# A change to a kernel

A Trainium2 kernel in raw Bass. Each change is traced through the code before it is run; then its result is given, and at the end why.

## The inputs

From the reference program:

~~~python
kernel_name = 'mk_decoder_preln_d2_seqx_r8_f08f6e'
~~~

The reference program's inputs, by name, type and shape:

~~~text
x: float32 [8, 128, 128]
ctx_768: float32 [8, 77, 96]
L0_attn_Wq: float32 [128, 1024]
L0_attn_Wkv: float32 [128, 2048]
L0_attn_Wo: float32 [1024, 128]
L0_attn_bo: float32 [128]
L0_attn_rel_emb: float32 [32, 16]
L0_xattn_Wq: float32 [128, 128]
L0_xattn_bq: float32 [128]
L0_xattn_Wk: float32 [96, 128]
L0_xattn_bk: float32 [128]
L0_xattn_Wv: float32 [96, 128]
L0_xattn_bv: float32 [128]
L0_xattn_Wo: float32 [128, 128]
L0_xattn_bo: float32 [128]
L0_ffn_gate_w: float32 [16, 128]
L0_ffn_expert_bias: float32 [16]
L0_ffn_w_gate: float32 [16, 128, 128]
L0_ffn_w_up: float32 [16, 128, 128]
L0_ffn_w_down: float32 [16, 128, 128]
L0_ffn_shared_gate_w: float32 [128, 128]
L0_ffn_shared_up_w: float32 [128, 128]
L0_ffn_shared_down_w: float32 [128, 128]
L1_attn_Wqkv: float32 [128, 384]
L1_attn_bqkv: float32 [384]
L1_attn_Wout: float32 [128, 128]
L1_attn_bout: float32 [128]
L1_attn_gamma: float32 [128]
L1_attn_beta: float32 [128]
L1_attn_W1: float32 [128, 512]
L1_attn_b1: float32 [512]
L1_attn_W2: float32 [512, 128]
L1_attn_b2: float32 [128]
L1_xattn_Wq: float32 [128, 128]
L1_xattn_bq: float32 [128]
L1_xattn_Wk: float32 [96, 128]
L1_xattn_bk: float32 [128]
L1_xattn_Wv: float32 [96, 128]
L1_xattn_bv: float32 [128]
L1_xattn_Wo: float32 [128, 128]
L1_xattn_bo: float32 [128]
L1_ffn_Wg: float32 [128, 8]
L1_ffn_W1: float32 [8, 128, 512]
L1_ffn_b1: float32 [8, 512]
L1_ffn_W2: float32 [8, 512, 128]
L1_ffn_b2: float32 [8, 128]
~~~

## The kernel

This version passes the check below. Parts that the changes do not touch are left out, as marked.

~~~python
from contextlib import ExitStack
import numpy as np
import concourse.bass as bass
from concourse import mybir
F32 = mybir.dt.float32
BF16 = mybir.dt.bfloat16
F32R = mybir.dt.float32r
ALU = mybir.AluOpType
ACT = mybir.ActivationFunctionType
AX = mybir.AxisListType.X
P = 128
B = 8
T = B * P
PAIRS = B // 2
PT2 = 2 * P
H = 16
DH0 = 64
DH = P // H
NKV = 77
CKV = 96
E0 = 16
# ... lines 22 to 30 left out
NG = 4
HG = 4
VW = DH + 1
CLASSES = [(0, 2, 1, 0), (2, 4, 2, 256), (6, 4, 4, 512), (10, 4, 8, 640), (14, 2, 16, 704)]
KEYCOLS = sum(P // s for s in STRIDES)
BLOCKS = [(0, 128, 0, 1), (128, 128, 1, 1), (256, 128, 2, 2), (384, 128, 4, 2), (512, 128, 6, 4), (640, 80, 10, 6)]
def free(ap, dims):
    return bass.AP(tensor=ap.tensor, offset=ap.offset, ap=[list(ap.ap[0])] + [list(d) for d in dims])
def shape_constants():
    head = np.arange(P) // DH
    head_of = (head[:, None] == np.arange(H)[None, :]).astype(np.float32)
    own = np.zeros((P, H), np.float32)
    for _, rows, h0, nh in BLOCKS:
        at = 0
        for h in range(h0, h0 + nh):
            n = P // STRIDES[h]
            own[at:at + n, h] = 1.0
            at += n
        assert at == rows
    rel = np.arange(P - 1, -P, -1)
    n = -rel
    ret = (n < 0).astype(np.int32) * 16
    n = np.abs(n)
    large = 8 + (np.log(np.maximum(n, 1).astype(np.float32) / np.float32(8))
                 / np.float32(np.log(16.0)) * np.float32(8)).astype(np.int32)
    bucket = ret + np.where(n < 8, n, np.minimum(large, 15))
    hot = (np.arange(32)[:, None] == bucket[None, :]).astype(np.float32)
    hot = np.concatenate([hot, np.zeros((32, 1), np.float32)], 1)
    pick = np.zeros((CKV, E0, P), np.float32)
    for e in range(E0):
        pick[[e, 32 + e, 64 + e], e, :] = 1.0
    earlier = (np.arange(P)[:, None] < np.arange(P)[None, :]).astype(np.float32)
# ... lines 63 to 69 stand in the diff
        def sb(name, shape, dt=F32):
            return stack.enter_context(nc.sbuf_tensor(f"{tag}{name}", shape, dt))
        def ps(name, shape=(P, 512), dt=F32):
            return stack.enter_context(nc.psum_tensor(f"{tag}{name}", list(shape), dt))
        def sem(name):
            return stack.enter_context(nc.semaphore(f"{tag}{name}"))
        return sb, ps, sem
    sb, _, gsem = tools(ctx, "")
    x_all = sb("x_all", [P, B, P])
    xn_all = sb("xn_all", [P, B, P])
    xnT_all = sb("xnT_all", [P, T])
    consts = sb("consts", [P, 2 * P + 2 * H + E1 + HG])
    ident = consts[:, 0:P]
    earlier_f = consts[:, P:2 * P]
    head_of = consts[:, 2 * P:2 * P + H]
    own = consts[:, 2 * P + H:2 * P + 2 * H]
    rank = consts[:, 2 * P + 2 * H:2 * P + 2 * H + E1]
    head_in_group = consts[:, 2 * P + 2 * H + E1:]
# ... lines 88 to 94 left out
    wq_three = [sb(f"wq_three{l}", [P, 4, CKV]) for l in range(2)]
    pick = sb("pick", [CKV, E0, P], BF16)
# ... lines 97 to 99 left out
    gate_w = sb("gate_w", [P, E0])
    ebias = sb("ebias", [P, E0])
# ... lines 102 to 104 left out
    we_hi, we_lo = (sb(n, [P, E0 + 1, 3, P], F32R) for n in ("we_hi", "we_lo"))
    we_split = gsem("we_split")
    routing = {n: gsem(n) for n in ("logits_done", "x_hi_done", "x_lo_done", "split", "wT_turned", "wT_ready")}
    tables = (pick, ident_bf, earlier, ones, gate_w, ebias, wg, b2, x_done, routing)
# ... lines 109 to 120 left out
    HB = B // 2
    def norm_vector(dve, n):
# ... lines 123 to 131 left out
        for b in range(B):
            dve.wait_ge(rstd_done, 2 * n + b // HB + 1)
            dve.tensor_scalar(xn_all[:, b, :], x_all[:, b, :], mv[:, b, 0:1], rstd[:, b:b + 1],
                              ALU.subtract, ALU.mult).then_inc(normed, 1)
# ... lines 136 to 140 left out
    def norm_tensor(pe, n, turned, half=None):
        for b in range(B) if half is None else range(HB * half, HB * half + HB):
            pe.wait_ge(normed, B * n + b + 1)
            pe.transpose(turned[b // 4][:, P * (b % 4):P * (b % 4) + P], xn_all[:, b, :], ident).then_inc(turn_done, 1)
    def norm_scalar(act, n, turned, half=None):
        for j in range(2) if half is None else (half,):
            act.wait_ge(turn_done, B * n + 4 * j + 4)
            act.activation(xnT_all[:, 512 * j:512 * j + 512], turned[j], ACT.Copy).then_inc(copied, 1)
    def layer_norm(tag, loads=None):
        with ExitStack() as st:
# ... lines 151 to 155 left out
            if loads is not None:
# ... lines 157 to 171 left out
    def setup_and_bias(bias0, w0, ctx0):
        wq, wkv, wo = w0
        ctxT, wv = ctx0
        with ExitStack() as st:
# ... lines 176 to 180 left out
            hot = sb("hot", [32, 2 * P])
# ... lines 182 to 184 left out
            wk = sb("wk", [CKV, 2, P])
# ... lines 186 to 193 left out
            def _(sp):
                sp.dma_start(rel[:, :], a["L0_attn_rel_emb"]).then_inc(ld_rel, 16)
                sp.dma_start(hot[:, :], a["hot"]).then_inc(ld_rel, 16)
# ... lines 197 to 200 left out
                table = bass.AP(tensor=scratch.tensor, offset=0, ap=[[1, P], [2 * P, H], [1, P]])
# ... lines 202 to 207 left out
            def _(act):
                act.dma_start(ctxT[0:CKV, :], a["ctxT"]).then_inc(ld_ctx, 16)
                for l, tag in ((0, "L0_xattn_"), (1, "L1_xattn_")):
                    act.dma_start(wk[:, l, :], a[tag + "Wk"]).then_inc(ld_ctx, 16)
                    act.dma_start(wv[0:CKV, P * l:P * l + P], a[tag + "Wv"]).then_inc(ld_ctx, 16)
                act.dma_start(consts[:, :], a["consts"]).then_inc(ld_ctx, 16)
                act.dma_start(cols[:, :], a["cols"]).then_inc(ld_ctx, 16)
                act.wait_ge(rel_mm, 1)
                act.activation(relT[:, :], p_rel[:, :], ACT.Copy).then_inc(rel_out, 1)
# ... lines 217 to 225 left out
            def _(pe):
                pe.wait_ge(ld_rel, 32)
                pe.matmul(p_rel[:, :], rel[:, :], hot[:, :], start=True, stop=True).then_inc(rel_mm, 1)
                pe.wait_ge(ld_ctx, 16 * 7)
                for l in range(2):
                    for j in range(2):
                        if (l, j) == (1, 1):
                            norm_tensor(pe, 0, p_x)
                        pe.matmul(p_k[2 * l + j][:, 0:4 * NKV], wk[:, l, :], ctxT[0:CKV, 4 * NKV * j:4 * NKV * (j + 1)],
                                  start=True, stop=True).then_inc(k_mm, 1)
            @block.vector
            def _(dve):
                for l in range(2):
                    dve.memset(vx[l][:, :, :, DH], 1.0).then_inc(ones_set, 1)
                dve.memset(ctxT[CKV:CKV + 1, :], 1.0).then_inc(ones_set, 1)
# ... lines 241 to 243 left out
                dve.tensor_copy(bias0[:, :, :], free(reversed0[:, 0, P - 1:P], [[P, H], [-1, P]])).then_inc(bias_out, 1)
# ... lines 245 to 250 left out
    def attention0(bias0, w0, ctx0, setup_sems):
# ... lines 252 to 256 left out
        WIDE = NG * DH0
        TURN, VALUE, OUT = 3, 4, 5
        with ExitStack() as st:
# ... lines 260 to 282 left out
            tb = [ps(f"turn{j}", (P, NG, P)) for j in range(2)]
            ob = ps("pv", (P, 4, P))
# ... lines 285 to 293 left out
            def rest_loads(sp):
                sp.dma_start(wo[:, :, :], a["L0_attn_Wo"].rearrange("(c p) n -> p c n", p=P)).then_inc(ld_rest, 16)
                n = 1
                for l, tag in ((0, "L0_xattn_"), (1, "L1_xattn_")):
# ... lines 298 to 301 left out
                    sp.dma_start(wv[CKV:CKV + 1, P * l:P * l + P], a[tag + "bv"].rearrange("(o n) -> o n", o=1)).then_inc(
# ... lines 303 to 309 left out
            def raw_part(what, hg):
                at = slice(WIDE * hg, WIDE * hg + WIDE)
# ... lines 312 to 315 left out
            def _(pe):
# ... lines 317 to 357 left out
                for n in range(G + OUT):
                    f, b = divmod(n, 2)
                    if n < G:
# ... lines 361 to 363 left out
                        for h in range(NG):
                            row = slice(DH0 * (h % 2), DH0 * (h % 2) + DH0)
                            at = slice(P * b, P * b + P)
                            mm = pe.matmul(score[h % 2][:, h // 2, :], qT[f % 2][row, h // 2, at],
                                           kT[f % 2][row, h // 2, at], start=True, stop=True)
                            if h >= 2:
                                mm.then_inc(S["scores_done"], 1)
# ... lines 371 to 413 left out
            def _(act):
                def fill_out(f, what):
# ... lines 416 to 418 left out
                    if what < 2:
                        if f >= 2:
                            act.wait_ge(S["scores_done"], 2 * (2 * f - 2))
                        dst = (qT, kT)[what][f % 2][:, :, :].rearrange("p c t -> p (c t)")
                        act.activation(dst, bank, ACT.Copy, scale=SC if what == 0 else 1.0).then_inc(S["fill_out"], 1)
                    else:
                        if f >= 3:
                            act.wait_ge(S["pv_done"], 2 * (2 * f - 4))
                        act.activation(v[f % 3][:, :, :].rearrange("p b d -> p (b d)"), bank,
                                       ACT.Copy).then_inc(S["fill_out"], 1)
                def context_values_out(c):
                    act.wait_ge(S["cv_done"], c + 1)
                    bank = fb[c % 2][0:NKV, :].rearrange("p (j l h d) -> p j l h d", j=2, l=2, d=DH)
                    for l in range(2):
                        act.activation(vx[l][:, 2 * c:2 * c + 2, :, 0:DH], bank[:, :, l, :, :],
                                       ACT.Copy).then_inc(S["cv_out"], 1)
                def rows_high(i, pairs):
                    at = slice(PT2 * i, PT2 * (i + pairs))
                    act.activation(x_hi[:, at], xnT_all[:, at], ACT.Copy).then_inc(S["x_hi_out"], pairs)
# ... lines 438 to 440 left out
                for hg in range(2):
                    for what in range(3):
                        act.activation(part(w_hi, what, hg), raw_part(what, hg), ACT.Copy).then_inc(S["w_hi_out"], 1)
# ... lines 444 to 446 left out
                for n in range(G + VALUE):
                    t = n - TURN
                    if 0 <= t < G:
# ... lines 450 to 452 left out
                        act.activation(pT[t % 2][:, :, :], tb[t % 2][:, :, :], ACT.Copy).then_inc(S["turned_out"], 1)
# ... lines 454 to 469 left out
            def _(dve):
                def rows_low(i, pairs):
                    at = slice(PT2 * i, PT2 * (i + pairs))
# ... lines 473 to 481 left out
                for n in range(G + OUT + 1):
                    if n < G:
                        hg = (n // 2) % 4
                        dve.wait_ge(S["scores_done"], 2 * n + 2)
# ... lines 486 to 519 left out
            def _(sp):
                rest_loads(sp)
                sp.dma_start(gate_w[:, :], a["gate_wT"]).then_inc(S["ld"], 16)
                sp.dma_start(ebias[:, :], a["L0_ffn_expert_bias"].rearrange("(o n) -> o n", o=1).to_broadcast(
                    [P, E0])).then_inc(S["ld"], 16)
                sp.dma_start(wg[:, :], a["L1_ffn_Wg"]).then_inc(S["ld"], 16)
                sp.dma_start(b2[:, :], a["L1_ffn_b2"]).then_inc(S["ld"], 16)
# ... lines 527 to 549 left out
                sp.wait_ge(S["ld"], 64)
# ... lines 551 to 553 left out
            def _(pool):
                def split_late(k):
                    hg, what = 2 + k // 3, k % 3
                    hi, lo, full = part(w_hi, what, hg), part(w_lo, what, hg), raw_part(what, hg)
                    pool.tensor_tensor(hi, full, free(one[:, :], [[0, WIDE]]), ALU.mult).then_inc(S["w_hi_late"], 1)
                    pool.wait_ge(S["w_hi_late"], k + 1)
                    pool.tensor_tensor(lo, full, hi.bitcast(F32), ALU.subtract).then_inc(S["w_lo_late"], 1)
                def split_keys(l):
# ... lines 562 to 564 left out
                    pool.tensor_tensor(k_hi[:, :], whole, free(one[:, :], [[0, B * NKV]]), ALU.mult).then_inc(S["k_split"], 1)
# ... lines 566 to 568 left out
                def key_block(n):
# ... lines 570 to 576 left out
                    pool.tensor_tensor(blk[which][:, j, :].rearrange("p (h k) -> p h k", h=HG),
                                       free((k_hi, k_lo)[which][:, NKV * b:NKV * b + NKV].bitcast(F32), [[0, HG], [1, NKV]]),
                                       free(head_in_group, [[1, HG], [0, NKV]]),
                                       ALU.mult).then_inc(S[("blk_hi_done", "blk_lo_done")[which]], 1)
                def split_expert(e):
                    hi, lo = (k[:, e, :, :].rearrange("p k m -> p (k m)") for k in (we_hi, we_lo))
                    pool.wait_ge(S[f"landed{e % 2}"], 16 * (e // 2 + 1))
                    pool.tensor_tensor(hi, raw[e % 2][:, :], free(one[:, :], [[0, 3 * P]]), ALU.mult).then_inc(we_split, 1)
# ... lines 585 to 591 left out
                for n in range(G):
                    pool.wait_ge(S["recip_done"], n + 1)
                    pool.tensor_tensor(p[n % 4][:, :, :], p[n % 4][:, :, :], free(r[:, n % 4, :], [[1, NG], [0, P]]),
                                       ALU.mult).then_inc(S["normed"], 1)
# ... lines 596 to 602 left out
                    if n == 2:
                        pool.memset(ones[:, :], 1.0).then_inc(S["cast"], 1)
                        pool.tensor_copy(earlier[:, :], earlier_f).then_inc(S["cast"], 1)
                        pool.tensor_copy(ident_bf[:, :], ident).then_inc(S["cast"], 1)
# ... lines 607 to 611 left out
    def cross_attention(l, loads=None, past_sems=()):
# ... lines 613 to 617 left out
        with ExitStack() as st:
            sb, ps, sem = tools(st, f"x{l}_")
            LATER = T - PT2
# ... lines 621 to 632 left out
            tb = ps("turn", (P, 2, 512))
            ob = ps("pv", (P, 4 * P))
# ... lines 635 to 664 left out
            def later_part(j):
                at = slice(0, PT2) if j == 0 else slice(PT2, LATER)
# ... lines 667 to 672 left out
            def _(sp):
                def keys(b):
# ... lines 675 to 677 left out
                for j in range(2):
                    at, to = later_part(j)
                    landed = S[f"qs_landed{j}"]
                    for part, (src, out) in enumerate(((q_hi, "q_hi_out"), (q_hi, "q_hi_out"), (q_lo, "q_lo_out"))):
                        sp.wait_ge(S[out], since[out] + j + 1)
                        for g in range(4):
                            sp.dma_start(qs[32 * part:32 * part + 32, g, to].bitcast(F32),
                                         src[32 * g:32 * g + 32, at].bitcast(F32)).then_inc(landed, 16)
# ... lines 686 to 690 left out
                for b in range(KEYS, B):
                    sp.wait_ge(S["scores_done"], since["scores_done"] + 2 * (b - KEYS) + 2)
                    keys(b)
            @block.tensor
            def _(pe):
# ... lines 696 to 707 left out
                for n in range(2 * SLOTS + 5):
# ... lines 709 to 732 left out
                    if n < STEPS:
# ... lines 734 to 742 left out
                        mm.then_inc(S["scores_done"], 1)
# ... lines 744 to 787 left out
            def _(act):
                act.preload_act_table(ACT.Exp)
                def first_high(g):
                    act.wait_ge(S["first_done"], since["first_done"] + g + 1)
                    act.activation(qs[:, g, 0:PT2], first_bank(g), ACT.Identity,
                                   bias=cols[0:CKV, 16 + 4 * l + g:17 + 4 * l + g]).then_inc(S["first_hi"], 1)
# ... lines 794 to 799 left out
                for j in range(2):
                    at, _ = later_part(j)
# ... lines 802 to 804 left out
                for n in range(2 * SLOTS + 5):
                    k, odd = divmod(n - 6, 2)
                    if not odd and 0 <= k < SLOTS:
                        act.wait_ge(S["slot_done"], since["slot_done"] + k + 1)
                        if k < B:
                            if k >= 2:
                                act.wait_ge(S["y_done"], since["y_done"] + k - 1)
                            act.activation(oT[k % 2][:, :], bk[:, 0:P], ACT.Copy).then_inc(S["oT_out"], 1)
                        if k >= 2:
                            act.activation(xnT_all[:, P * (k - 2):P * (k - 1)], bk[:, P:2 * P],
                                           ACT.Copy).then_inc(S["xT_out"], 1)
                    b = batch_at(n, 3)
                    if b is not None:
# ... lines 818 to 820 left out
                        act.activation(oS[b % 2][:, :], ob[:, :], ACT.Copy).then_inc(S["o_out"], 1)
                    k = n - 1
                    if 0 <= k < STEPS:
# ... lines 824 to 826 left out
                        act.activation(pT[k % 2][:, :, :], tb[0:NKV, :, :], ACT.Copy).then_inc(S["turned_out"], 1)
# ... lines 828 to 834 left out
            def _(dve):
# ... lines 836 to 843 left out
                def later_low(j):
                    at, _ = later_part(j)
# ... lines 846 to 851 left out
                for n in range(2 * B + 8):
# ... lines 853 to 860 left out
                    if n < STEPS:
                        dve.wait_ge(S["scores_done"], since["scores_done"] + n + 1)
# ... lines 863 to 895 left out
                    if b is not None:
                        dve.wait_ge(S["back_done"], since["back_done"] + b + 1)
                        dve.reciprocal(r[:, :], back[:, :, DH]).then_inc(S["recip_done"], 1)
# ... lines 899 to 901 left out
                        dve.tensor_tensor(o[b % 2][:, :].rearrange("p (h d) -> p h d", d=DH), back[:, :, 0:DH],
                                          free(r[:, 0:1], [[1, H], [0, DH]]), ALU.mult).then_inc(S["normed"], 1)
            @block.gpsimd
            def _(pool):
# ... lines 906 to 909 left out
                for n in range(2 * B + 8):
# ... lines 911 to 916 left out
                    if b is not None:
# ... lines 918 to 921 left out
                        pool.tensor_scalar(xn_all[:, b, :], x_all[:, b, :], mv[:, b, 0:1], rstd[:, b:b + 1],
                                           ALU.subtract, ALU.mult).then_inc(S["xn_done"], 1)
# ... lines 924 to 945 left out
def split_weights(dve, comb, experts, parts, rest, split, before=0):
# ... lines 947 to 957 left out
def mixture0(nc, tools, spread, x_all, xnT_all, consts, tables, w_hi, w_lo, w_split):
    ident = consts[:, 0:P]
    _, _, _, _, gate_w, ebias, _, _, _, routing = tables
    HALF = T // 2
    HB = B // 2
# ... lines 963 to 969 left out
    with ExitStack() as st:
        sb, ps, sem = tools(st, "e0_")
        x_hi, x_lo = (sb(n, [P, T], F32R) for n in ("x_hi", "x_lo"))
        scores, sel, left, mask, comb = (sb(n, [P, B, E0]) for n in ("scores", "sel", "left", "mask", "comb"))
# ... lines 974 to 988 left out
        S = {n: sem(n) for n in names} | routing
# ... lines 990 to 1009 left out
        def _(pe):
# ... lines 1011 to 1028 left out
            def combine_turned(half):
# ... lines 1030 to 1034 left out
                for b in range(HB):
                    mm = pe.transpose(rb[0:E0, P * b:P * b + P], comb[:, HB * half + b, :], ident)
                mm.then_inc(S["wT_turned"], 1)
            def y_turned(half):
# ... lines 1039 to 1042 left out
                for b in range(HB):
                    mm = pe.transpose(rb[:, P * b:P * b + P], yT[half][:, P * b:P * b + P], ident)
                mm.then_inc(S["turn_done"], 1)
            for b in range(B):
                mm = pe.matmul(logits[:, b, :], xnT_all[:, P * b:P * b + P], gate_w[:, :], start=True, stop=True)
            mm.then_inc(S["logits_done"], 1)
            pe.wait_ge(w_split, 2 * (E0 + 1))
# ... lines 1050 to 1062 left out
        def _(act):
            def high_part(u):
# ... lines 1065 to 1067 left out
                act.activation(h_hi[u % 2][:, :], h[u % 2][:, :], ACT.Copy).then_inc(S["hi_done"], 1)
            def combine_out(half):
                part = slice(HALF * half, HALF * half + HALF)
                act.wait_ge(S["wT_turned"], half + 1)
                act.activation(wT[:, part], rb[0:E0, :], ACT.Copy).then_inc(S["wT_ready"], 1)
            def y_out(half):
                act.wait_ge(S["y_done"], LAST_OF[half] + 1)
                act.activation(yT[half][:, :], yb[half][:, :], ACT.Copy).then_inc(S["yT_out"], 1)
            act.wait_ge(S["logits_done"], 1)
            act.activation(scores[:, :, :], logits, ACT.Sigmoid).then_inc(S["scored"], 1)
            for half in range(2):
                part = slice(HALF * half, HALF * half + HALF)
                act.activation(x_hi[:, part], xnT_all[:, part], ACT.Copy).then_inc(S["x_hi_done"], 1)
# ... lines 1081 to 1097 left out
        def _(pool):
            for u in range(ROUTED, N):
# ... lines 1100 to 1104 left out
                pool.tensor_tensor(gc[k % 2][:, :], g[u % 2][:, :], c[k % NC][:, :], ALU.mult).then_inc(S["weighted"], 1)
        @block.vector
        def _(dve):
            for half in range(2):
                part = slice(HALF * half, HALF * half + HALF)
                dve.wait_ge(S["x_hi_done"], half + 1)
                dve.tensor_tensor(x_lo[:, part], xnT_all[:, part], x_hi[:, part].bitcast(F32),
# ... lines 1112 to 1118 left out
            def route(half):
                mine = range(HB * half, HB * half + HB)
                at = slice(HB * half, HB * half + HB)
                own_values(dve.tensor_tensor(sel[:, at, :], scores[:, at, :], free(ebias[:, :], [[0, HB], [1, E0]]), ALU.add))
                own_values(*[dve.max(best[:, b, :], sel[:, b, :]) for b in mine])
                own_values(*[dve.match_replace(left[:, b, :], best[:, b, :], sel[:, b, :], LOWEST) for b in mine])
                own_values(dve.tensor_tensor(mask[:, at, :], left[:, at, :], sel[:, at, :], ALU.not_equal))
                own_values(dve.tensor_tensor(mask[:, at, :], mask[:, at, :], scores[:, at, :], ALU.mult))
                own_values(dve.tensor_reduce(total[:, at], mask[:, at, :], AX, ALU.add))
                own_values(dve.reciprocal(inv[:, at], total[:, at]))
                dve.scalar_tensor_tensor(out=comb[:, at, :], in0=mask[:, at, :], scalar=ROUTE_SCALE,
                                         in1=free(inv[:, HB * half:HB * half + 1], [[1, HB], [0, E0]]), op0=ALU.mult,
                                         op1=ALU.mult).then_inc(S["combined"], 1)
            def values(u):
# ... lines 1133 to 1141 left out
                dve.tensor_tensor(h[u % 2][:, :], ub[u % 3][:, :], by[:, :], ALU.mult).then_inc(S["made"], 1)
# ... lines 1143 to 1162 left out
def attention1(nc, a, tools, layer_norm, x_all, xn_all, xnT_all, consts, rows, cols, eps_pow, pick):
    bout, b2, gamma, beta = (rows[:, k, :] for k in (2, 3, 4, 5))
    ident = consts[:, 0:P]
    head_of = consts[:, 2 * P:2 * P + H]
    own = consts[:, 2 * P + H:2 * P + 2 * H]
    SC = float(DH) ** -0.5
    NF = FF // P
    SPLIT = 512
    GROUPS = [[c for c in CLASSES if c[3] < SPLIT], [c for c in CLASSES if c[3] >= SPLIT]]
    GBLOCKS = [[k for k in BLOCKS if k[0] < SPLIT], [k for k in BLOCKS if k[0] >= SPLIT]]
    WIDTH = [SPLIT, KEYCOLS - SPLIT]
    VALUES = [(0, 0, 2, 1, 1, 128, None), (0, 2, 4, 2, 2, 64, 0), (0, 6, 4, 4, 4, 32, 128), (0, 10, 4, 4, 8, 16, 256),
              (64, 14, 2, 2, 16, 8, 320)]
    XK = 336
    NGP = 4
    NSH = 2 * len(CLASSES)
    NTO = 6
    EVAC, TURN, PV, NORM = 1, 2, 3, 4
    HB = B // 2
    HT = HB * P
    def shifts(n):
        return len(CLASSES) * ((n + 1) // 2) + len(GROUPS[0]) * ((n + 1) % 2)
    def turns(n):
        return 3 * ((n + 1) // 2) + (n + 1) % 2
    with ExitStack() as top:
        sb, _, top_sem = tools(top, "a1_")
        wqkv = sb("wqkv", [P, 3 * P])
# ... lines 1190 to 1196 stand in the diff
        keys_or_relu = sb("keys_or_relu", [P, B * KEYCOLS])
        kb = keys_or_relu[:, :].rearrange("p (b k) -> p b k", b=B)
        vm = sb("vm", [P, B, H, DH + 1])
        s = [sb(f"s{j}", [P, SPLIT]) for j in range(4)]
        p = [sb(f"p{j}", [P, SPLIT]) for j in range(4)]
        pT = [sb(f"pT{j}", [P, 4, P]) for j in range(2)]
        m = sb("m", [P, 2, H])
        r = sb("r", [P, 2, H])
        o = sb("o", [P, B, P])
        oT = sb("oT", [P, T])
        y = sb("y", [P, B, P])
        hh = sb("hh", [P, B, P])
        hT = oT
        rl = keys_or_relu[:, 0:NF * T].rearrange("p (f t) -> p f t", f=NF)
        st6 = sb("st6", [P, B, 6])
        mv = sb("mv", [P, B, 2])
        var = sb("var", [P, B])
        rstd = sb("rstd", [P, B])
        ld = top_sem("ld")
        def loads(sp):
# ... lines 1217 to 1222 stand in the diff
            _, ps, sem = tools(st, "b1_")
            sbk = [ps(f"score{j}") for j in range(4)]
# ... lines 1225 to 1231 stand in the diff
            S = {n: sem(n) for n in names}
            pick_f = top.enter_context(nc.sbuf_tensor("b1_pick_f", [CKV, E0 * P], F32))
            block = st.enter_context(nc.Block())
            def pairs(engine, lag, body):
                body(0, True, range(NGP))
                with engine.Fori(1, PAIRS, 1) as i:
                    body(i, False, range(NGP))
                body(PAIRS, False, range(lag))
            def here(first, last, g):
                return (not first or g >= 0) and (not last or g < 0)
            @block.sync
            def _(sp):
# ... lines 1244 to 1261 stand in the diff
                    for n in steps:
                        if not last:
                            b, g = divmod(n, 2)
                            pe.wait_ge(S["kb_done"], NSH * i + shifts(n))
                            if g == 0:
                                pe.wait_ge(S["q_ready"], 2 * i + b + 1)
                            if not first:
                                pe.wait_ge(S["shifted"], NSH * i + shifts(n - 4))
                            else:
                                pe.wait_ge(S["qk_out"], 4)
                            pe.matmul(sbk[n][:, 0:WIDTH[g]], qs[b][:, :],
                                      kb[:, bass.ds(2 * i + b, 1), SPLIT * g:SPLIT * g + WIDTH[g]], start=True,
                                      stop=True).then_inc(S["scores_done"], 1)
                        k = n - TURN
                        if here(first, last, k):
                            g = k % 2
                            pe.wait_ge(S["exp_done"], NGP * i + k + 1)
                            if first and k < 2:
                                pe.wait_ge(S["v_out"], 6)
                            else:
                                pe.wait_ge(S["turned_out"], NTO * i + turns(k - 2))
                            for j, (col, n_rows, _, _) in enumerate(GBLOCKS[g]):
                                at = col - SPLIT * g
                                mm = pe.transpose(tb[g][0:n_rows, j, :], p[k % 4][:, at:at + n_rows], ident)
                            mm.then_inc(S["turn_done"], 1)
                        k = n - PV
                        if here(first, last, k):
# ... lines 1289 to 1292 left out
                            for j, (_, n_rows, h0, nh) in enumerate(GBLOCKS[g]):
                                mm = pe.matmul(ob[b % 2][:, h0:h0 + nh, :], pT[g][0:n_rows, j, :],
                                               vm[0:n_rows, bass.ds(2 * i + b, 1), h0:h0 + nh, :], start=True, stop=True)
                            mm.then_inc(S["pv_done"], 1)
                pairs(pe, PV, body)
                for b in range(B):
                    pe.wait_ge(S["normed"], b + 1)
                    pe.transpose(sbk[b // HB][:, P * (b % HB):P * (b % HB) + P], o[:, b, :], ident).then_inc(S["oT_done"], 1)
# ... lines 1301 to 1304 left out
                for h in range(2):
                    pe.wait_ge(S["h_ready"], h + 1)
                    for b in range(HB * h, HB * h + HB):
                        mm = pe.transpose(tb[h][:, b % HB, :], hh[:, b, :], ident)
                    mm.then_inc(S["hT_done"], 1)
                    pe.wait_ge(S["hT_out"], h + 1)
                    for f in range(NF):
                        if h == 1:
                            pe.wait_ge(S["relu_done"], f + 1)
                        pe.matmul(sbk[f][:, :], w1[:, P * f:P * f + P], hT[:, HT * h:HT * h + HT],
                                  start=True, stop=True).then_inc(S["up_done"], 1)
                for h in range(2):
                    for b in range(HB * h, HB * h + HB):
                        for f in range(NF):
                            pe.wait_ge(S["relu_done"], NF * h + f + 1)
                            mm = pe.matmul(pv[h][:, P * (b % HB):P * (b % HB) + P], rl[:, f, P * b:P * b + P], w2[:, f, :],
                                           start=(f == 0), stop=(f == NF - 1))
                    mm.then_inc(S["down_done"], 1)
            @block.scalar
# ... lines 1324 to 1337 stand in the diff
                def body(i, first, steps):
                    last = isinstance(i, int) and i == PAIRS
                    for n in steps:
                        if not last:
                            b, g = divmod(n, 2)
                            if g == 0:
                                act.wait_ge(S["scores_done"], NGP * i + n + 1)
                                act.activation(qs[1 - b][:, :], q[:, bass.ds(PT2 * i + P * (b + 1), P)],
                                               ACT.Copy).then_inc(S["q_ready"], 1)
                            act.wait_ge(S["shifted"], NSH * i + shifts(n))
                            if not first:
                                act.wait_ge(S["turn_done"], NGP * i + n - 3)
                            act.activation(p[n][:, 0:WIDTH[g]], s[n][:, 0:WIDTH[g]], ACT.Exp,
                                           scale=SC).then_inc(S["exp_done"], 1)
                        k = n - EVAC
                        if here(first, last, k):
# ... lines 1354 to 1357 left out
                            if g == 0:
                                act.activation(pT[0][:, :, :], tb[0][:, :, :], ACT.Copy).then_inc(S["turned_out"], 1)
                            else:
                                for j, (_, n_rows, _, _) in enumerate(GBLOCKS[1]):
                                    act.activation(pT[1][0:n_rows, j, :], tb[1][0:n_rows, j, :],
                                                   ACT.Copy).then_inc(S["turned_out"], 1)
                pairs(act, EVAC, body)
                for h in range(2):
                    act.wait_ge(S["oT_done"], HB * (h + 1))
                    act.activation(oT[:, HT * h:HT * h + HT], sbk[h][:, :], ACT.Identity,
                                   bias=cols[:, 8:9]).then_inc(S["oT_out"], 1)
                for h in range(2):
                    act.wait_ge(S["hT_done"], h + 1)
                    act.wait_ge(S["y_done"], B)
                    act.activation(hT[:, HT * h:HT * h + HT], tb[h][:, :, :], ACT.Copy).then_inc(S["hT_out"], 1)
                    for f in range(NF):
                        act.wait_ge(S["up_done"], NF * h + f + 1)
                        act.activation(rl[:, f, HT * h:HT * h + HT], sbk[f][:, :], ACT.Relu,
                                       bias=cols[:, 9 + f:10 + f]).then_inc(S["relu_done"], 1)
            @block.gpsimd
# ... lines 1378 to 1391 stand in the diff
                    pool.tensor_tensor(rstd[:, h], var[:, h], eps_pow[:, h], ALU.pow).then_inc(S["rstd_ready"], 1)
            @block.vector
            def _(dve):
                dve.memset(q[:, T:T + P], 0.0).then_inc(S["vm_set"], 1)
                dve.memset(vm[:, :, :, :], 0.0).then_inc(S["vm_set"], 1)
                dve.wait_ge(S["vm_set"], 2)
                dve.tensor_copy(vm[:, :, :, DH], free(own, [[0, B], [1, H]])).then_inc(S["vm_set"], 1)
                for h in range(2):
                    dve.wait_ge(S["v_done"], h + 1)
                    for r0, r1, h0, h1 in ((0, P, 0, 10), (0, 64, 10, 14), (64, 80, 14, 16)):
                        src = tb[h][r0:r1, :, DH * h0:DH * h1].rearrange("p b (h d) -> p b h d", d=DH)
                        dve.tensor_tensor(vm[r0:r1, HB * h:HB * h + HB, h0:h1, 0:DH], src,
                                          free(own[r0:r1, h0:h1], [[0, HB], [1, h1 - h0], [0, DH]]),
                                          ALU.mult).then_inc(S["v_out"], 1)
                def body(i, first, steps):
                    last = isinstance(i, int) and i == PAIRS
                    for n in steps:
                        if not last:
                            b, g = divmod(n, 2)
                            before = shifts(n - 1)
                            dve.wait_ge(S["scores_done"], NGP * i + n + 1)
                            for h0, nh, stride, col in GROUPS[g]:
                                keys, c0 = P // stride, col - SPLIT * g
                                dve.tensor_reduce(m[:, b, h0:h0 + nh],
                                                  free(sbk[n][:, c0:c0 + nh * keys], [[keys, nh], [1, keys]]),
# ... lines 1417 to 1419 left out
                            for k, (h0, nh, stride, col) in enumerate(GROUPS[g]):
                                keys, c0 = P // stride, col - SPLIT * g
                                dve.wait_ge(S["max_done"], NSH * i + before + k + 1)
                                dve.tensor_tensor(free(s[n][:, c0:c0 + nh * keys], [[keys, nh], [1, keys]]),
                                                  free(sbk[n][:, c0:c0 + nh * keys], [[keys, nh], [1, keys]]),
                                                  free(m[:, b, h0:h0 + nh], [[1, nh], [0, keys]]),
                                                  ALU.subtract).then_inc(S["shifted"], 1)
                        b, g = divmod(n - NORM, 2)
                        if g == 1 and here(first, last, b):
                            dve.wait_ge(S["pv_done"], NGP * i + 2 * b + 2)
                            dve.reciprocal(r[:, b % 2, :], ob[b % 2][:, :, DH]).then_inc(S["recip_done"], 1)
                            dve.wait_ge(S["recip_done"], 2 * i + b + 1)
                            dve.tensor_tensor(o[:, bass.ds(2 * i + b, 1), :].rearrange("p b (h d) -> p (b h) d", d=DH),
                                              ob[b % 2][:, :, 0:DH],
                                              free(r[:, b % 2, :], [[1, H], [0, DH]]), ALU.mult).then_inc(S["normed"], 1)
# ... lines 1435 to 1443 left out
                def norm(k, h):
# ... lines 1445 to 1450 left out
                    own_values(*[dve.tensor_scalar(y[:, b, :], y[:, b, :], mv[:, b, 0:1], rstd[:, b:b + 1],
                                                   ALU.subtract, ALU.mult) for b in of_half])
                    own_values(dve.tensor_tensor(ys[h], ys[h], free(gamma, [[0, HB], [1, P]]), ALU.mult))
                ys, hs, xs, ns = halves(y), halves(hh), halves(x_all), halves(xn_all)
                own_values(*[dve.tensor_tensor(ns[h], ns[h], free(bout, [[0, HB], [1, P]]), ALU.add) for h in range(2)])
# ... lines 1456 to 1459 left out
                for h in range(2):
                    norm(h, h)
                    dve.tensor_tensor(hs[h], ys[h], free(beta, [[0, HB], [1, P]]), ALU.add).then_inc(S["h_ready"], 1)
                dve.wait_ge(S["h_ready"], 2)
                own_values(*[dve.tensor_tensor(ns[h], hs[h], free(b2, [[0, HB], [1, P]]), ALU.add) for h in range(2)],
                           *[dve.tensor_tensor(xs[h], xs[h], free(beta, [[0, HB], [1, P]]), ALU.add) for h in range(2)])
                for h in range(2):
                    dve.wait_ge(S["down_done"], h + 1)
                    own_values(dve.tensor_tensor(ys[h], pv[h][:, :].rearrange("p (b d) -> p b d", d=P), ns[h], ALU.add))
                    norm(2 + h, h)
                    own_values(dve.tensor_tensor(xs[h], xs[h], ys[h], ALU.add))
def mixture1(nc, a, tools, cross_attention, x_all, xn_all, xnT_all, consts, tables):
    ident = consts[:, 0:P]
    rank = consts[:, 2 * P + 2 * H:2 * P + 2 * H + E1]
    pick, ident_bf, earlier, ones, _, _, wg, b2, x_done, routing = tables
    NF = FF // P
    with ExitStack() as top:
        sb, _, top_sem = tools(top, "m1_")
# ... lines 1478 to 1487 left out
        parts = sb("parts", [P, B, CKV], BF16)
        rest = sb("rest", [P, B, E0])
        wT = sb("wT", [CKV, T], BF16)
        landed = [top_sem(f"landed{j}") for j in range(2)]
        b1_landed = [top_sem(f"b1_landed{j}") for j in range(2)]
        def load(sp, j, e):
            sp.dma_start(w1[j][:, :], a["L1_ffn_W1"][bass.ds(e, 1), :, :].rearrange(
                "o p m -> (o p) m")).then_inc(landed[j], 16)
            sp.dma_start(w2[j][:, :, :], a["L1_ffn_W2"][bass.ds(e, 1), :, :].rearrange(
                "o (f p) d -> (o p) f d", p=P)).then_inc(landed[j], 16)
        def load_bias(sp, j, e):
            sp.dma_start(b1[j][:, :], a["b1_1"][bass.ds(e, 1), :, :].rearrange(
# ... lines 1500 to 1506 left out
        with ExitStack() as st:
# ... lines 1508 to 1520 left out
            turned = cb[0][0:CKV, :].bitcast(BF16)
# ... lines 1522 to 1527 left out
            def _(sp):
                sp.wait_ge(S["y_done"], 1)
                with sp.Fori(1, E1 // 2, 1) as i:
# ... lines 1531 to 1536 left out
            def _(pe):
# ... lines 1538 to 1551 left out
                def weight(u, k, row, first=False):
# ... lines 1553 to 1555 left out
                    pe.matmul(cb[half][:, :], row, wT[:, HALF * half:HALF * half + HALF], start=True,
# ... lines 1557 to 1571 left out
                pe.transpose(hb[0][:, 0:E1], b2[:, :], ident[0:E1, 0:E1]).then_inc(S["b2_done"], 1)
# ... lines 1573 to 1614 left out
            def _(act):
                def gelus(u, k, j, lot, first=False):
# ... lines 1617 to 1623 left out
                    for f in range(NF + 1):
# ... lines 1625 to 1628 left out
                        if f >= 1:
                            act.wait_ge(S["gelu_done"], NF * u + f)
                            act.activation(h_hi[half][f - 1][:, :], h[half][f - 1],
                                           ACT.Copy).then_inc(S["hi_done"], 1)
                def weight(u, k, first=False):
# ... lines 1634 to 1637 left out
                    act.activation(cs[half][:, :], cb[half][:, :], ACT.Copy).then_inc(S["c_out"], 1)
                for k in range(2):
                    part = slice(HALF * k, HALF * k + HALF)
                    act.activation(x_hi[:, part], xnT_all[:, part], ACT.Copy).then_inc(S["x_hi_done"], 1)
# ... lines 1642 to 1647 left out
                act.activation(wT[:, :], turned, ACT.Copy).then_inc(S["wT_ready"], 1)
# ... lines 1649 to 1652 left out
                with act.Fori(1, E1 // 2, 1) as i:
# ... lines 1654 to 1657 left out
            def _(pool):
# ... lines 1659 to 1662 left out
                def split(hi, lo, full, done, count):
                    pool.tensor_tensor(hi, full, free(one[:, :], [[0, FF]]), ALU.mult).then_inc(done, 1)
# ... lines 1665 to 1676 left out
                with pool.Fori(1, E1 // 2, 1) as i:
# ... lines 1678 to 1680 left out
            def _(dve):
                for k in range(2):
                    part = slice(HALF * k, HALF * k + HALF)
                    dve.wait_ge(S["x_hi_done"], k + 3)
                    dve.tensor_tensor(x_lo[:, part], xnT_all[:, part], x_hi[:, part].bitcast(F32),
# ... lines 1686 to 1694 left out
                def each(v):
                    return free(v[:, :], [[1, B], [0, E1]])
                ranks = free(rank, [[0, B], [1, E1]])
                def first_of_best(mask, values, value_max):
                    done(dve.tensor_tensor(t1[:, :, :], values, each(value_max), ALU.is_equal))
                    done(dve.tensor_tensor(t1[:, :, :], t1[:, :, :], ranks, ALU.mult))
# ... lines 1701 to 1709 left out
                done(dve.tensor_tensor(gates[:, :, :], gates[:, :, :], each(v2), ALU.mult))
# ... lines 1711 to 1713 left out
                done(dve.tensor_scalar(t2[:, :, :], mask1[:, :, :], -1.0, 1.0, ALU.mult, ALU.add))
                done(dve.tensor_tensor(logits[:, :, :], logits[:, :, :], t2[:, :, :], ALU.mult))
                done(dve.scalar_tensor_tensor(out=logits[:, :, :], in0=mask1[:, :, :], scalar=LOWEST,
                                              in1=logits[:, :, :], op0=ALU.mult, op1=ALU.add))
# ... lines 1718 to 1720 left out
                for mask, gate in ((mask1, g1), (mask2, g2)):
                    done(dve.tensor_tensor(t1[:, :, :], gates[:, :, :], mask[:, :, :], ALU.mult))
# ... lines 1723 to 1727 left out
                for mask, gate, pos, dst in ((mask1, g1, pos1, comb), (mask2, g2, pos2, t2)):
                    done(dve.scalar_tensor_tensor(out=t1[:, :, :], in0=pos, scalar=CAP - 0.5,
                                                  in1=mask[:, :, :], op0=ALU.is_lt, op1=ALU.mult))
                    done(dve.tensor_tensor(gate[:, :], gate[:, :], den[:, :], ALU.mult))
                    done(dve.tensor_tensor(dst[:, :, :], t1[:, :, :], each(gate), ALU.mult))
# ... lines 1733 to 1736 left out
                def unit(u, half, bias):
                    dve.wait_ge(S["y_done"], u + 1)
                    dve.wait_ge(S["c_out"], u + 1)
                    dve.scalar_tensor_tensor(out=t[half][:, :], in0=yb[half][:, :], scalar=bias, in1=cs[half][:, :],
                                             op0=ALU.add, op1=ALU.mult).then_inc(S["scaled"], 1)
# ... lines 1742 to 1753 left out
                with dve.Fori(1, E1 // 2, 1) as i:
                    for k in range(4):
                        low_parts(4 * i + k, k % 2)
                        unit(4 * i + k - 1, (k - 1) % 2, b2T[:, bass.ds(2 * i + (k - 1) // 2, 1)])
# ... lines 1758 to 1763 left out
_PLAIN = ["x", "L0_attn_Wq", "L0_attn_Wkv", "L0_attn_Wo", "L0_attn_bo", "L0_attn_rel_emb", "L0_xattn_Wq",
# ... lines 1765 to 1768 left out
def kernel(**inputs):
    import concourse.bacc as _bacc
    from concourse.bass_utils import run_bass_kernel_spmd as _run
    g = {k: np.asarray(v) for k, v in inputs.items()}
    arrays = {n: np.ascontiguousarray(g[n]) for n in _PLAIN}
    arrays["ctxT"] = np.ascontiguousarray(g["ctx_768"].transpose(2, 0, 1).reshape(CKV, B * NKV))
    arrays["gate_wT"] = np.ascontiguousarray(g["L0_ffn_gate_w"].T)
    w = [np.concatenate([g["L0_ffn_" + n], g["L0_ffn_shared_" + s][None]]) for n, s in
         (("w_gate", "gate_w"), ("w_up", "up_w"), ("w_down", "down_w"))]
    arrays["experts0"] = np.ascontiguousarray(np.stack([x.transpose(0, 2, 1) for x in w], 2))
    arrays["b1_1"] = np.ascontiguousarray(g["L1_ffn_b1"].reshape(E1, FF // P, P).transpose(0, 2, 1))
    names = ("L0_xattn_bq", "L0_xattn_bk", "L0_xattn_bv", "L1_xattn_bq", "L1_xattn_bk", "L1_xattn_bv")
    pad = np.zeros((3, P), np.float32)
    three = np.zeros((8, P), np.float32)
    for l, n in enumerate(("L0_xattn_bq", "L1_xattn_bq")):
        three[4 * l:4 * l + 4, 0:CKV] = np.tile(g[n].reshape(4, 1, 32), (1, 3, 1)).reshape(4, CKV)
    arrays["cols"] = np.ascontiguousarray(np.concatenate(
        [np.stack([g[n] for n in names]), g["L1_attn_bqkv"].reshape(3, P), g["L1_attn_b1"].reshape(4, P), pad, three]).T)
# ... lines 1787 to 1793 stand in the diff
    out = nc.dram_tensor("out_0", (B, P, P), F32, kind="ExternalOutput").ap()
    scratch = nc.dram_tensor("scratch", (H, 2 * P), F32, kind="Internal").ap()
    spread0 = nc.dram_tensor("spread0", (E0, T), F32, kind="Internal").ap()
    kstack = nc.dram_tensor("kstack", (2, B, CKV, 4, HG * NKV), F32, kind="Internal").ap()
    program(nc, a, out, scratch, spread0, kstack)
    r = _run(nc, [{"in_" + n: v for n, v in arrays.items()}], core_ids=[0])
    return r.results[0]["out_0"]
~~~

## The check

Each version is built for the chip and then run in the instruction-level simulator with its race detector on. The run must end, and the outputs must be finite and agree with the reference within bounds. A version can fail by a data race, a semaphore race, a deadlock, NaN or inf, wrong values, a read of memory that it has not written, or a refusal by the build. The simulator fills memory that was never written with NaN and refuses most reads of bytes that still belong to an earlier tile. The race detector takes semaphore waits and drains, with what follows from them, as order. Queue order serves between TensorE's matmuls and transposes, except in the row-tile case below; on another engine it does not order a compute instruction's write after an earlier compute instruction's read, whatever the distance. It also counts as data races, when nothing orders them, two engines on one PSUM bank and 32-partition quadrant, reads included; two matmuls from different row tiles of one tiling mode into one bank and quadrant; and two Pool instructions in which different Q7 cores both read or both write the same 16 partitions, the cores being counted from each operand's start partition. A wait on an engine's compute instruction covers its earlier compute instructions. Most reads of SBUF or PSUM bytes last written under another tensor's name are refused, padding included.

## Change 1, to the kernel above

~~~diff
--- before.py
+++ after.py
@@ -63,7 +63,15 @@
     rank = np.broadcast_to(np.arange(E1, 0, -1, dtype=np.float32), (P, E1))
     in_group = (head[:, None] % HG == np.arange(HG)[None, :]).astype(np.float32)
     wide = np.concatenate([np.eye(P, dtype=np.float32), earlier, head_of, own, rank, in_group], 1)
-    return np.ascontiguousarray(wide), hot, pick.reshape(CKV, E0 * P)
+    select = np.zeros((P, 336), np.float32)
+    at = 0
+    for reps, stride in ((2, 2), (4, 4), (4, 8), (2, 16)):
+        for _ in range(reps):
+            n = P // stride
+            select[np.arange(n) * stride, at + np.arange(n)] = 1.0
+            at += n
+    assert at == select.shape[1]
+    return np.ascontiguousarray(wide), hot, pick.reshape(CKV, E0 * P), select
 def program(nc, a, out, scratch, spread0, kstack):
     ctx = ExitStack()
     def tools(stack, tag):
@@ -1190,7 +1198,8 @@
         wout = sb("wout", [P, P])
         w1 = sb("w1", [P, FF])
         w2 = sb("w2", [P, NF, P])
-        xk = sb("xk", [P, B, XK])
+        sel = sb("sel", [P, XK])
+        vs = sb("vs", [P, B, P])
         q = sb("q", [P, T + P])
         qs = [sb(f"qs{j}", [P, P]) for j in range(2)]
         kk = sb("kk", [P, T])
@@ -1217,6 +1226,7 @@
             sp.dma_start(wqkv[:, :], a["L1_attn_Wqkv"]).then_inc(ld, 16)
             sp.dma_start(wout[:, :], a["L1_attn_Wout"]).then_inc(ld, 16)
             sp.dma_start(w1[:, :], a["L1_attn_W1"]).then_inc(ld, 16)
+            sp.dma_start(sel[:, :], a["select"]).then_inc(ld, 16)
             sp.dma_start(w2[:, :, :], a["L1_attn_W2"].rearrange("(f p) d -> p f d", p=P)).then_inc(ld, 16)
         layer_norm("n3_", loads)
         with ExitStack() as st:
@@ -1225,7 +1235,7 @@
             tb = [ps(f"turn{j}", (P, 4, P)) for j in range(2)]
             pv = [ps(f"pv{j}") for j in range(2)]
             ob = [k[:, 0:H * (DH + 1)].rearrange("p (h d) -> p h d", h=H) for k in pv]
-            names = ("vm_set", "xk_ready", "qk_done", "qk_out", "q_ready", "v_done", "v_out", "kb_done", "scores_done",
+            names = ("vm_set", "v_all_done", "v_all_out", "qk_done", "qk_out", "q_ready", "v_done", "v_out", "kb_done", "scores_done",
                      "max_done", "shifted", "exp_done", "turn_done", "turned_out", "pv_done", "recip_done", "normed",
                      "oT_done", "oT_out", "y_done", "step", "var_ready", "rstd_ready", "h_ready", "hT_done", "hT_out",
                      "up_done", "relu_done", "down_done", "pick_landed", "pick_cast")
@@ -1244,18 +1254,22 @@
                 sp.dma_start(pick_f[:, :], a["pick"]).then_inc(S["pick_landed"], 16)
             @block.tensor
             def _(pe):
-                pe.wait_ge(ld, 64)
+                pe.wait_ge(ld, 80)
                 for h in range(2):
                     for j in (1, 0):
                         pe.matmul(sbk[2 * h + j][:, :], wqkv[:, P * j:P * j + P], xnT_all[:, HT * h:HT * h + HT],
                                   start=True, stop=True).then_inc(S["qk_done"], 1)
                 for h in range(2):
-                    pe.wait_ge(S["xk_ready"], 4 * h + 4)
                     for b in range(HB * h, HB * h + HB):
-                        for row, h0, nh, reps, _, keys, at in VALUES:
-                            lhs = xnT_all[:, P * b:P * b + P] if at is None else xk[:, b, at:at + reps * keys]
-                            mm = pe.matmul(tb[h][row:row + reps * keys, b % HB, DH * h0:DH * (h0 + nh)], lhs,
-                                           wqkv[:, 2 * P + DH * h0:2 * P + DH * (h0 + nh)], start=True, stop=True)
+                        mm = pe.matmul(pv[h][:, P * (b % HB):P * (b % HB) + P], xnT_all[:, P * b:P * b + P],
+                                       wqkv[:, 2 * P:3 * P], start=True, stop=True)
+                    mm.then_inc(S["v_all_done"], 1)
+                for h in range(2):
+                    pe.wait_ge(S["v_all_out"], h + 1)
+                    for row, h0, nh, reps, _, keys, at in VALUES:
+                        rows_of = ident if at is None else sel[:, at:at + reps * keys]
+                        mm = pe.matmul(tb[h][row:row + reps * keys, :, DH * h0:DH * (h0 + nh)], rows_of,
+                                       vs[:, HB * h:HB * h + HB, DH * h0:DH * (h0 + nh)], start=True, stop=True)
                     mm.then_inc(S["v_done"], 1)
                 def body(i, first, steps):
                     last = isinstance(i, int) and i == PAIRS
@@ -1324,14 +1338,14 @@
             def _(act):
                 act.preload_act_table(ACT.Exp)
                 for h in range(2):
-                    for _, _, _, reps, stride, keys, at in VALUES[1:]:
-                        act.activation(free(xk[:, HB * h, at:at + 1], [[XK, HB], [keys, reps], [1, keys]]),
-                                       free(xnT_all[:, HT * h:HT * h + 1], [[P, HB], [0, reps], [stride, keys]]),
-                                       ACT.Copy).then_inc(S["xk_ready"], 1)
                     for k, j in enumerate((1, 0)):
                         act.wait_ge(S["qk_done"], 2 * h + k + 1)
                         act.activation((q, kk)[j][:, HT * h:HT * h + HT], sbk[2 * h + j][:, :], ACT.Identity,
                                        bias=cols[:, 6 + j:7 + j]).then_inc(S["qk_out"], 1)
+                for h in range(2):
+                    act.wait_ge(S["v_all_done"], h + 1)
+                    act.activation(vs[:, HB * h:HB * h + HB, :], pv[h][:, :].rearrange("p (b d) -> p b d", d=P),
+                                   ACT.Copy).then_inc(S["v_all_out"], 1)
                 act.wait_ge(S["qk_out"], 4)
                 act.wait_ge(S["vm_set"], 3)
                 act.activation(qs[0][:, :], q[:, 0:P], ACT.Copy).then_inc(S["q_ready"], 1)
@@ -1378,14 +1392,15 @@
             def _(pool):
                 pool.wait_ge(S["pick_landed"], 16)
                 pool.tensor_copy(pick[:, :, :].rearrange("p e m -> p (e m)"), pick_f[:, :]).then_inc(S["pick_cast"], 1)
-                pool.wait_ge(S["qk_out"], 4)
-                with pool.Fori(0, B, 1) as b:
-                    for h0, nh, stride, col in CLASSES:
-                        keys = P // stride
-                        dst = free(kb[:, bass.ds(b, 1), col:col + nh * keys], [[keys, nh], [1, keys]])
-                        pool.tensor_tensor(dst, free(kk[:, bass.ds(P * b, P)], [[0, nh], [stride, keys]]),
-                                           free(head_of[:, h0:h0 + nh], [[1, nh], [0, keys]]),
-                                           ALU.mult).then_inc(S["kb_done"], 1)
+                for half in range(2):
+                    pool.wait_ge(S["qk_out"], 2 * half + 1)
+                    with pool.Fori(HB * half, HB * half + HB, 1) as b:
+                        for h0, nh, stride, col in CLASSES:
+                            keys = P // stride
+                            dst = free(kb[:, bass.ds(b, 1), col:col + nh * keys], [[keys, nh], [1, keys]])
+                            pool.tensor_tensor(dst, free(kk[:, bass.ds(P * b, P)], [[0, nh], [stride, keys]]),
+                                               free(head_of[:, h0:h0 + nh], [[1, nh], [0, keys]]),
+                                               ALU.mult).then_inc(S["kb_done"], 1)
                 for k in range(4):
                     h = slice(HB * (k % 2), HB * (k % 2) + HB)
                     pool.wait_ge(S["var_ready"], k + 1)
@@ -1787,7 +1802,7 @@
     for l in range(2):
         wq = g[f"L{l}_xattn_Wq"].reshape(P, 4, 1, 32)
         arrays[f"wq_three{l}"] = np.ascontiguousarray(np.tile(wq, (1, 1, 3, 1)).reshape(P, 4 * CKV))
-    arrays["consts"], arrays["hot"], arrays["pick"] = shape_constants()
+    arrays["consts"], arrays["hot"], arrays["pick"], arrays["select"] = shape_constants()
     nc = _bacc.Bacc("TRN2", target_bir_lowering=False, num_devices=1)
     a = {n: nc.dram_tensor("in_" + n, v.shape, mybir.dt.from_np(v.dtype), kind="ExternalInput").ap()
          for n, v in arrays.items()}
~~~

### Trace

1. The hunks, in order.
   - `shape_constants` builds `select` [128, 336] and returns four values.
   - `attention1` drops `xk` [P, 8, 336] and adds `sel` [P, 336] and `vs` [P, 8, 128].
   - `loads` gains a DMA of `sel` on `ld`.
   - `names` loses `xk_ready` and gains `v_all_done` and `v_all_out`.
   - The PE waits for `ld` 80, computes whole-V products into `pv[0]` and `pv[1]`, then selects rows into `tb[h]`.
   - ACT loses the `xk` gathers and gains two copies from `pv[h]` to `vs`.
   - Pool splits its `kb` loop into halves with waits `qk_out` 1 and 3.
   - The host unpacks `arrays["select"]`.

2. `select`: does its column order match `VALUES`? The pairs (2,2), (4,4), (4,8), (2,16) give 2·64 = 128, 4·32 = 128, 4·16 = 64 and 2·8 = 16 columns, starting at 0, 128, 256 and 320. `VALUES` has `at` 0, 128, 256, 320 with `reps * keys` 128, 128, 64, 16. The total is 336, so the assert holds. Column `at + k` has its one at row `stride * k`. The old gather read `xnT_all` with `[[P, HB], [0, reps], [stride, keys]]`, so its column k was token `stride * k`. The rows selected are the same. Reusing the names `n` and `at` there harms nothing printed, because `hot` and `own` are already built.

3. Space and names: 8·336·4 = 10752 bytes per partition leave; 1344 + 4096 = 5440 arrive. SBUF use falls. PSUM has four `score`, two `turn` and two `pv` banks, as before. One more semaphore is net; the printed lines do not allow a total, and the block's list has only about 33 names.

4. Load count: `loads` now issues `wqkv`, `wout`, `w1`, `sel`, `w2`, five DMAs, so `ld` ends at 80. `pe.wait_ge(ld, 80)` is the full sum, so no partial increment mix can satisfy it early. The Trainium skill's DMA page says only the full count means that all data landed; 80 is that count. `sel` is written wholly by that DMA from `a["select"]`, whose shape [128, 336] comes from the array itself.

5. Does the full-V matmul have its operands and bank? For h = 0, b = 0..3 the output is `pv[0][:, 128b:128b+128]`; for h = 1, b = 4..7, `pv[1]`. The stationary operand is `xnT_all[:, 128b:...]`, which the preceding q/k matmuls read too, with no new wait needed in this block. The moving operand is `wqkv[:, 256:384]`. Four `start=True` matmuls share a bank: each clears bits over that bank, but none accumulates across columns, so data stays. Only the last one increments; the skill states that matmuls complete in program order, so `v_all_done` covers all four. All 512 columns on 128 partitions are written before the read.

6. ACT's copy: `act.wait_ge(S["v_all_done"], h + 1)` then reads `pv[h]` as [P, 4, 128] into `vs[:, 4h:4h+4, :]`. While ACT reads `pv[0]`, the PE may write `pv[1]` or sit waiting; those are different banks. Could the PE overwrite `pv[0]` through `ob`, a view of the same tensors? `ob` matmuls come in `body`, after both `pe.wait_ge(S["v_all_out"], 1)` and `2`. Both reads are finished by then. PSUM to SBUF by ACT is legal.

7. The selection matmuls, shapes. Entry 0: `ident` [128, 128], moving `vs[:, 0:4, 0:16]`, N = 64, output `tb[0][0:128, :, 0:16]`, [128, 4, 16]. Entry 1: heads 2..5, M = 128, N = 4·32 = 128. Entry 3: M = 64 at rows 0..63, columns 80..111. Entry 4: M = 16 at rows 64..79, columns 112..127, N = 64. Every output is within one 2 KiB bank, and each has the matching [M, 4, 8·nh] moving shape. All contract over K = 128, so there are no different row tiles; starts at 0 and 64 are legal column tiles. The fifth entry's clear touches quadrant 2 bits only and nothing accumulates. Values: a one-hot times fp32 `vs` gives V at token `stride * k`, the same product taken in another order; zeros meet finite values only.

8. DVE reads `tb[h]` after `v_done` h + 1: rows 0..127 heads 0..9, rows 0..63 heads 10..13, rows 64..79 heads 14..15. Entries 0 to 2 cover the first, entry 3 the second, entry 4 the third. Nothing unwritten is read. While DVE reads `tb[0]` the PE writes `tb[1]`, another bank; later transposes into `tb` wait `v_out` 6.

9. ACT's new order: removing `xk_ready` leaves no printed waiter for it. `qk_out` increments run kk half 0 (1), q half 0 (2), kk half 1 (3), q half 1 (4), since `enumerate((1, 0))` puts j = 1 first. Then the two `vs` copies, then `wait_ge(qk_out, 4)`.

10. Pool: half 0 waits `qk_out` 1. Is `kk` ready for b = 0..3? Increment 1 is `kk[:, 0:512]`, exactly those tokens. Half 1 waits 3, which is `kk[:, 512:1024]`, for b = 4..7. Only ACT increments this semaphore, in order, so a wait has one meaning. Trips: b = 0 gives 5 increments, b = 3 ends at 20, b = 4 resumes at 21, b = 7 ends at 40. PE waits `NSH * i + shifts(n)`, with `NSH` = 10 per pair and the same class order, so the count agrees. `kb` regions are disjoint per b, and each core uses the same partitions from start 0. `head_of` comes from `consts`, loaded earlier. `kb` is SBUF, legal for Pool.

11. Score banks: does the early Pool start let scores overwrite `sbk` before ACT drains q and k? In the first trip the PE takes `pe.wait_ge(S["qk_out"], 4)` before each score matmul, so the four copies are done. The split does not touch that line.

12. Deadlock check: the PE issues four q/k and eight V matmuls without waiting on ACT; ACT needs `qk_done` 1..4 and `v_all_done` 1, 2, all produced; the PE then needs `v_all_out`, produced next. DVE needs `v_done`, then ACT needs `vm_set` 3, which DVE supplies before any `v_done` wait. Pool's wait on `pick_landed` depends on SP alone. No cycle forms.

13. Weighing: the riskiest new access is the reuse of `pv` as a V staging bank ahead of `ob`, closed by `pe.wait_ge(S["v_all_out"], h + 1)` for both halves; next is the earlier Pool start, closed by the j = 1 first order. Left-out lines could hold a stray use of `xk`, but nothing printed suggests one. The forecast is a pass.

Verdict before the run: it passes the check (chance of passing: 92 in 100).

### Result

The version passed the check.

## Why change 1 passed

A near version was refused by the build:

~~~text
IndexError: index 336 is out of bounds for axis 1 with size 336
  line 1805, in kernel: arrays["consts"], arrays["hot"], arrays["pick"], arrays["select"] = shape_constants()
  line 71, in shape_constants: select[np.arange(n) * stride, at + np.arange(n)] = 1.0
~~~

From that version to this one:

~~~diff
--- before.py
+++ after.py
@@ -66,5 +66,5 @@
     select = np.zeros((P, 336), np.float32)
     at = 0
-    for reps, stride in ((4, 2), (4, 4), (4, 8), (2, 16)):
+    for reps, stride in ((2, 2), (4, 4), (4, 8), (2, 16)):
         for _ in range(reps):
             n = P // stride
~~~

The place most easily broken is the layout of `select`, which replaces the old strided gather and must match `VALUES`. The tuple `((2, 2), (4, 4), (4, 8), (2, 16))` gives 2·64, 4·32, 4·16 and 2·8 columns. Blocks start at 0, 128, 256 and 320 and end at 336, the same `at` values and widths as `VALUES`. The end at 336 is what `assert at == select.shape[1]` checks. Column `at + k` holds its one at row `stride * k`, the token that the old gather took.

The near version wrote `(4, 2)`. Its first four blocks fill 256 columns, and the stride-4 blocks then start at 256, 288 and 320. The block at 320 needs columns 320 to 351, so numpy stops with `index 336 is out of bounds`, before any program exists.

On the device, `pv` serves first as a staging bank. `pe.wait_ge(S["v_all_out"], h + 1)` stands before the selecting matmuls for both halves, so ACT has filled `vs`, and emptied `pv`, before `ob` reuses those banks. Pool's waits of 1 and 3 on `qk_out` each follow a `kk` half, since ACT iterates `enumerate((1, 0))`. These rules come from the code; the index rule comes from the message.

On a chip. No chip run of this version is shown, and a pass in the simulator leaves that open.

The trace in hindsight. The forecast was right. Step 2 decided it for the point that the near version breaks: it recounted 128, 128, 64 and 16 columns against `VALUES` and reached 336. Steps 6 and 10 closed the device risks with `v_all_out` and the order of `qk_out`.

Step 3 is loose in one count: "only about 33 names"; the new tuple holds 32, one more than the old 31. Step 7 misstates one shape: the moving operand is [128, 4, 8·nh] in every entry, and only the output has M partitions, which differs for the fourth and fifth entries. Nothing rested on either.

Step 13 left open a "stray use of `xk`" in left-out lines; the pass settles that the build met none. Step 3 formed no semaphore total, and the pass settles that the build accepted it.

To carry over. When a strided gather is replaced by a one-hot selection matrix built on the host, add up the block widths and starts against the table that slices it, and check that the staged operand is waited for before the selecting matmul and before its bank is reused.
